# A change to a kernel

A Trainium2 kernel in raw Bass. Each change is traced through the code before it is run; then its result is given, and at the end why.

## The inputs

From the reference program:

~~~python
kernel_name = 'mk_decoder_postln_d1_seqx_r4_9b294b'
~~~

The reference program's inputs, by name, type and shape:

~~~text
x: float32 [4, 512, 256]
ctx_1024: float32 [4, 512, 256]
mask_Bx1x1xS2_ff0: float32 [4, 1, 1, 512]
L0_attn_Wq: float32 [256, 256]
L0_attn_bq: float32 [256]
L0_attn_Wk: float32 [256, 256]
L0_attn_bk: float32 [256]
L0_attn_Wv: float32 [256, 256]
L0_attn_bv: float32 [256]
L0_attn_Wg: float32 [256, 1]
L0_attn_bg: float32 [1]
L0_xattn_Wq: float32 [256, 256]
L0_xattn_bq: float32 [256]
L0_xattn_Wk: float32 [256, 256]
L0_xattn_bk: float32 [256]
L0_xattn_Wv: float32 [256, 256]
L0_xattn_bv: float32 [256]
L0_xattn_Wo: float32 [256, 256]
L0_xattn_bo: float32 [256]
L0_ffn_clip_x: float32 [1]
L0_ffn_clip_down: float32 [1]
L0_ffn_w_gate: float32 [704, 256]
L0_ffn_w_up: float32 [704, 256]
L0_ffn_w_down: float32 [256, 704]
~~~

## The kernel

This version passes the check below. Parts that the changes do not touch are left out, as marked.

~~~python
import math
from contextlib import ExitStack
import numpy as np
import concourse.bass as bass
from concourse import mybir
F32 = mybir.dt.float32
BF16 = mybir.dt.bfloat16
F16 = mybir.dt.float16
I32 = mybir.dt.int32
ALU = mybir.AluOpType
ACT = mybir.ActivationFunctionType
AX = mybir.AxisListType
P = 128
B, S, H = 4, 512, 256
NH, DH = 16, 16
I = 704
HC = H // P
CH = NH // HC
NT = S // P
GH = 4
NG = NH // GH
TG = GH * NT
VC = 32
IT = -(-I // P)
ISZ = [min(P, I - P * i) for i in range(IT)]
# ... lines 26 to 38 left out
QMAX = 127.0
MAGIC = 12582912.0
LN_SHIFT = 43
EPS = 1e-5
LOW = -3.0e38
SCALE = 1.0 / math.sqrt(DH)
FT = B * S // P
TC = B * S // 512
# ... lines 47 to 52 left out
    what, rest = task[0], task[1:]
    if what in ("q", "k"):
# ... lines 55 to 84 left out
    return job[0] in ("q", "k", "v", "wo") or job[0] == "gate" and job[2] == 0
def make_plan():
    groups = [("s", 0, g) for g in range(NG)]
# ... lines 88 to 91 left out
    def add(group=None, tasks=(), at=(), fetch=(), stacks=None):
        p1 = None if group is None else groups.index(group)
        last = steps[-1] if steps else None
        if stacks is None:
            stacks = [p1 + 1] if p1 is not None and p1 + 1 < len(groups) else []
        s = Step(p1, last and last.p1, last and last.shift, last and last.p2, list(fetch), list(stacks))
        if s.shift is not None:
            at = [(0, ("shift", s.shift)), (5, ("m", s.shift)), (6, ("load_m", s.shift))] + list(at)
        if s.norm is not None:
            at = [(2, ("last_context", s.norm)), (2, ("oT", s.norm)),
                  (4, ("norm", s.norm))] + list(at)
        for slot, job in at:
            s.items[slot].append(job)
        for lo, hi, task in tasks:
            jobs, after = expand(task), lo
            for k, job in enumerate(jobs):
                slot = max(after, min(hi, lo + k * (hi - lo + 1) // len(jobs)))
                if job[0] in BANK_JOBS:
                    near = [i for i in (LONG_SLOTS if long_job(job) else QUIET_SLOTS)
                            if slot <= i <= slot + 1 and not any(j[0] in BANK_JOBS for j in s.items[i])]
                    slot = near[0] if near else slot
                    after = min(slot + (QK_APART if job[0] in ("q", "k") else 1), TG - 1)
                s.items[slot].append(job)
                if job[0] in ("q", "k"):
                    s.items[slot] += [("middle", *job), ("low", *job)]
        for slot in range(1, TG):
            if any(job[0] in BANK_JOBS for job in s.items[slot - 1]):
                continue
            s.items[slot - 1] += [("half", *job) for job in s.items[slot] if long_job(job)]
        steps.append(s)
    add(("s", 0, 0), stacks=[2, 3], fetch=[("xT", 1)],
        tasks=[(1, 4, ("v", "s", 0)), (6, 15, ("lpB", 0))])
# ... lines 124 to 134 left out
    for b in range(2, B):
        more = b < B - 1
        add(("s", b, 0), tasks=[(1, 12, ("q", "c", b - 1)), (14, 14, ("x1bias", b - 1))], fetch=[("xT", b + 1)] if more else [])
        add(("s", b, 1), tasks=[(0, 10, ("k", "c", b - 1)), (7, 15, ("lpB", b))])
        add(("s", b, 2), tasks=[(6, 14, ("v", "c", b - 1))]
            + ([(0, 6, ("gate", b + 1)), (8, 15, ("pens", b + 1, (0,)))] if more else []))
        add(("s", b, 3), fetch=[("cT", b)] + ([] if more else [("weights", 0)]), tasks=[(0, 9, ("wo", b - 2)), (12, 15, ("ln2", b - 2))])
        if more:
            add(("c", b - 1, 0), fetch=[("xres", b)], tasks=[(0, 15, ("pens", b + 1, (1, 2)))])
            add(("c", b - 1, 1), tasks=[(2, 13, ("q", "s", b + 1)), (0, 15, ("pens", b + 1, (3,)))])
            add(("c", b - 1, 2), tasks=[(0, 10, ("k", "s", b + 1)), (8, 15, ("residual", b))])
            add(("c", b - 1, 3), at=[(0, ("ln", b + 1))], tasks=[(5, 14, ("v", "s", b + 1)), (2, 13, ("ln1", b))])
        else:
            add(("c", b - 1, 0), fetch=[("xres", b), ("weights", 1)], tasks=[(2, 13, ("k", "c", b)), (2, 15, ("wprep", 0))])
            add(("c", b - 1, 1), tasks=[(2, 15, ("wprep", 1))])
            add(("c", b - 1, 2), tasks=[(7, 10, ("residual", b)), (13, 15, ("ln1", b))])
            add(("c", b - 1, 3), tasks=[(0, 4, ("q", "c", b)), (14, 14, ("x1bias", b))])
    add(("c", B - 1, 0), fetch=[("weights", 2)])
    add(("c", B - 1, 1), at=[(13, ("v", "c", B - 1, 0))])
# ... lines 154 to 161 stand in the diff
    + [("q", "s", 0, 0), ("middle", "q", "s", 0, 0), ("low", "q", "s", 0, 0),
       ("k", "s", 0, 0), ("middle", "k", "s", 0, 0), ("low", "k", "s", 0, 0),
       ("gate", 0, 1), ("reach", 0),
       ("q", "s", 0, 1), ("middle", "q", "s", 0, 1), ("low", "q", "s", 0, 1),
       ("k", "s", 0, 1), ("middle", "k", "s", 0, 1), ("low", "k", "s", 0, 1)] \
    + expand(("pens", 0, range(NT))) + [("ln", 0), ("own_rows",)]
BANK_JOBS = ("q", "k", "v", "gate", "lpB", "x1T", "c2T", "wo", "wturn", "m", "norm")
def every_job(steps):
    return PROLOGUE + [job for s in steps for slot in s.items for job in slot]
def decoder_layer(nc, a, out):
    groups, steps = make_plan()
    every = every_job(steps)
    every_set = set(every)
    unit = {job: n for n, job in enumerate(j for j in every if j[0] in BANK_JOBS)}
    qk_at = {job: n for n, job in enumerate(j for j in every if j[0] in ("q", "k"))}
    def last_self(b):
        return groups.index(("s", b, NG - 1))
    def last_cross(b):
        return groups.index(("c", b, NG - 1))
    with ExitStack() as whole:
        def sem(name):
            return whole.enter_context(nc.semaphore(name))
        ps = whole.enter_context(nc.psum_tensor("ps", [P, 8, 512], F32))
# ... lines 185 to 188 left out
        def sb(name, shape, dt, ctx=whole):
            return ctx.enter_context(nc.sbuf_tensor(name, shape, dt))
        ident_f = sb("ident_f", [P, P], F32)
        ident_b = sb("ident_b", [P, P], BF16)
        ident_h = sb("ident_h", [P, P], F16)
        ones_f = sb("ones_f", [P, P], F32)
        x2 = sb("x2", [P, FT, H], F32)
        gateT = sb("gateT", [P, HC, I], BF16)
        upT = sb("upT", [P, HC, I], BF16)
        downT = sb("downT", [P, IT, H], BF16)
        w_scale = sb("w_scale", [P, 2 * IT + HC], F32)
        down_row = sb("down_row", [P, H], F32)
        amax = sb("amax", [P, IT + IT * TC // 2], F32)
        clips = sb("clips", [P, 2], F32)
        table_call = sb("table_call", [P, 2], F32)
        sig = sb("sig", [P, 2], F32)
        scal = sb("scal", [P, 9], F32)
# ... lines 206 to 213 left out
        W = {n: sb("w_" + n, [P, HC, H], F32, att) for n in ("qs", "ks", "vs", "qc", "kc", "vc", "o")}
# ... lines 215 to 251 left out
        x1 = sb("x1", [P, 2, NT, H], F32, att)
        x1T = sb("x1T", [P, HC, S], F32, att)
        c2T = sb("c2T", [P, HC, S], F32, att)
# ... lines 255 to 263 left out
        h_all = sb("h_all", [P, IT, B * S], F32, ffn)
        h_int = sb("h_int", [P, IT, B * S], BF16, ffn)
# ... lines 266 to 272 left out
        out_row = sb("out_row", [P, H], F32, ffn)
        ffn.close()
        loaded = {n: sem("loaded_" + n) for n in ("gate", "qk", "v", "keys", "queries", "masks", "xT", "cT", "xres0", "xres1", "mask0", "mask1")}
# ... lines 276 to 290 left out
        max_done = sem("max_done")
# ... lines 292 to 295 left out
        exp_done = sem("exp_done")
# ... lines 297 to 303 left out
        pen_made = sem("penalties_made")
        lp_made = sem("log_penalties_made")
        lp_hi_made = sem("penalty_high_parts")
        x1_made = sem("x1_made")
# ... lines 308 to 313 stand in the diff
        mask_col_made = sem("mask_columns_scaled")
        w_quantised = sem("weight_quantised")
        f_top = sem("ffn_maxima")
        f_exp = sem("clip_exp")
        table_ready = sem("silu_table_loaded")
        f_bank = sem("ffn_maxima_moved")
# ... lines 320 to 323 left out
        gu_full = sem("gate_up_products")
        silu_made = sem("silu_made")
        h_made = sem("hidden_made")
        up_made = sem("up_scaled")
# ... lines 328 to 333 stand in the diff
        y_scaled = sem("out_rows_scaled")
# ... lines 335 to 340 stand in the diff
        def bank_bf(u):
            return bank(u).bitcast(BF16)
        def before(eng, u):
            if u >= 2:
# ... lines 345 to 347 left out
        def used(eng, *units):
            for bank_no in (0, 1):
                mine = [u // 2 + 1 for u in units if u % 2 == bank_no]
                if mine:
                    eng.wait_ge(side_free[bank_no], max(mine))
        def strip(t):
            return neg_abs[:, (NT - 1 - t) * P:(NT - 1 - t) * P + S]
        def norms_of(kind, b):
            return [unit[("norm", groups.index((kind, b, g)))] for g in range(NG)]
# ... lines 357 to 363 left out
        def slots_behind(lag, late):
            lags = sorted({lag, *late.values()}, reverse=True)
            for k in range(len(slots) + lags[0]):
                s, i = slots[k] if k < len(slots) else (None, None)
                jobs = []
                for behind in lags:
                    if 0 <= k - behind < len(slots):
                        then, at = slots[k - behind]
# ... lines 372 to 388 left out
        def _(sp):
            def rows(w):
                return w.rearrange("(c p) n -> p c n", p=P)
            for what, pairs in (("gate", [(xT[:, 0, :, :], rows(a["xT"][0])), (wg[:, :], a["Wg"]), (bg[:, :], a["bg"])]),
# ... lines 393 to 395 left out
                for dst, src in pairs:
                    sp.dma_start(dst, src).then_inc(loaded[what], 16)
            def store_parts(jobs):
                for job in jobs:
                    if job[0] == "low":
                        what, kind, b, c = job[1:]
                        w = qk_at[job[1:]]
                        sp.wait_ge(parts_made[w % 2], w // 2 + 1)
                        sp.dma_start(parts_d[(what, kind)][b, c].rearrange("a d h n -> (d h) a n"),
                                     parts[:, w % 2, :, :]).then_inc(parts_stored[w % 2], 16)
            def load_stack(n):
                kind, b, g = groups[n]
                for x in "qk":
                    w = qk_at[(x, kind, b, g // 2)]
                    sp.wait_ge(parts_stored[w % 2], 16 * (w // 2 + 1))
                if n >= RING:
                    sp.wait_ge(exp_scores, TG * (n - RING + 1))
# ... lines 413 to 427 left out
            def load_weight(n):
# ... lines 429 to 433 left out
                else:
                    sp.dma_start(w_raw[n][:, 0:IT - 1, :], rows(src[0:P * (IT - 1), :])).then_inc(w_loaded[n], 16)
                    sp.dma_start(w_raw[n][0:ISZ[-1], IT - 1, :], src[P * (IT - 1):I, :]).then_inc(w_loaded[n], 16)
            def fetch(what, b):
                if what == "xT":
                    if b >= 2:
                        used(sp, *units_of(("v", "s", b - 2)))
                    sp.dma_start(xT[:, b % 2, :, :], rows(a["xT"][b])).then_inc(loaded["xT"], 16)
                elif what == "cT":
                    if b:
                        used(sp, *units_of(("v", "c", b - 1)))
                    sp.dma_start(cT[:, :, :], rows(a["cT"][b])).then_inc(loaded["cT"], 16)
                elif what == "xres":
                    if b >= 2:
                        sp.wait_ge(x2_made, b - 1)
                    sp.dma_start(x1[:, b % 2, :, :], a["x"][b].rearrange("(t p) n -> p t n", p=P))\
                        .then_inc(loaded[f"xres{b % 2}"], 16)
                elif what == "keys":
                    for dst, src in ((W["kc"][:, :, :], rows(a["Wkc"])), (W["vc"][:, :, :], rows(a["Wvc"])),
                                     (bias_v["c"][:, :], a["bvc"])):
                        sp.dma_start(dst, src).then_inc(loaded["keys"], 16)
                elif what == "queries":
                    for dst, src in ((W["qc"][:, :, :], rows(a["Wqc"])), (W["o"][:, :, :], rows(a["Wo"])),
                                     (bias_o[:, :], a["bo"])):
                        sp.dma_start(dst, src).then_inc(loaded["queries"], 16)
                elif what == "mask":
                    sp.dma_start(mask_row0[:, :], a["mask_rows"][0]).then_inc(loaded["mask0"], 16)
                elif what == "masks":
                    sp.dma_start(mask_col[:, :, :], a["mask_col"]).then_inc(loaded["masks"], 16)
                    sp.dma_start(clips[:, :], a["clips"]).then_inc(loaded["masks"], 16)
                    sp.dma_start(mask_rest[:, :, :], a["mask_rows"][1:B].rearrange("b p n -> p b n"))\
                        .then_inc(loaded["mask1"], 16)
                else:
                    n = b
                    if n == 0:
                        used(sp, *units_of(("lpB", B - 1)))
                        sp.wait_ge(lp_made, B)
                    elif n == 1:
                        used(sp, *units_of(("lpB", B - 1)))
                        sp.wait_ge(max_done, TG * (last_self(B - 1) + 1))
                    else:
                        sp.wait_ge(pv_done, NT * (last_self(B - 1) + 1))
                    load_weight(n)
            for s in steps:
                jobs = [job for slot in s.items for job in slot]
                urgent = any(("low", x, groups[n][0], groups[n][1], groups[n][2] // 2) in jobs
# ... lines 480 to 482 left out
                for n in s.stacks:
                    load_stack(n)
                for what, b in s.fetch:
                    fetch(what, b)
# ... lines 487 to 493 stand in the diff
            sp.wait_ge(out_stored[1], 16 * (TC // 2))
        @block.gpsimd
        def _(pool):
            g = nc.gpsimd
            made = 0
            def const(ins):
                nonlocal made
                made += 1
                ins.then_inc(consts, 1)
                pool.wait_ge(consts, made)
            const(g.memset(ones_f[:, :], 1.0))
# ... lines 505 to 511 left out
            const(g.memset(ident_f[:, :], 0.0))
# ... lines 513 to 527 left out
            def link(ins):
                nonlocal chain
                chain += 1
                ins.then_inc(pool_step, 1)
                pool.wait_ge(pool_step, chain)
            def multiply(n, i):
# ... lines 534 to 537 left out
                pool.wait_ge(exp_done, T + 1)
                g.tensor_tensor(probs[:, T % NP, :], probs[:, T % NP, :], penT[:, MUL_KT.index(kt), :], ALU.mult)\
                    .then_inc(pen_applied, 1)
            def shift(n):
                pool.wait_ge(max_done, TG * (n + 1))
# ... lines 543 to 551 left out
            def do(job):
# ... lines 553 to 566 left out
                elif job[0] in ("x1stats", "x2stats") and job[2] == NT - 1:
                    inverse_deviation()
                elif job[0] == "x1bias":
                    used(pool, *[unit[("x1T", job[1], c)] for c in range(HC)])
                    pool.wait_ge(loaded["queries"], 16 * 3)
                    rows = x1[:, job[1] % 2, :, :]
                    g.tensor_tensor(rows, rows, bias_o[:, :].unsqueeze(1).broadcast_to((P, NT, H)), ALU.add)\
                        .then_inc(x1_biased, 1)
            for job in PROLOGUE:
                do(job)
            for s, i, items in slots_behind(POOL_LAG, POOL_LATE):
                if s is not None and s.p2 is not None and groups[s.p2][0] == "s" and i // GH in MUL_KT:
                    multiply(s.p2, i)
                for job in items:
                    do(job)
            for n in range(IT * TC):
                if by_pool(n):
                    it, tc, m, k = n // TC, n % TC, ISZ[n // TC], pools(n)
                    pool.wait_ge(up_made, k + 1)
# ... lines 586 to 596 stand in the diff
                k = norms % 2
                g.tensor_tensor(shift_y[:, k, :], mv[:, k, :, 0], rstd[:, k, :], ALU.mult).then_inc(pool_step, 1)
                chain += 1
                pool.wait_ge(pool_step, chain)
                g.tensor_tensor(shift_y[:, k, :], shift_y[:, k, :], minus_one[:, :], ALU.mult).then_inc(shift_y_made, 1)
        @block.scalar
        def _(act):
            s_ = nc.scalar
            def copy_out(dst, src, u):
                return s_.activation(dst, src, ACT.Copy).then_inc(side_free[u % 2], 1)
            def do(job):
                what, u = job[0], unit.get(job)
                if u is not None and what not in ("v", "wo", "norm") and job != ("wturn", 2, 2):
                    full(act, u)
                if what in ("q", "k"):
# ... lines 612 to 618 left out
                    for dst in (proj[:, w % 2, :], parts[:, w % 2, 0, :]):
                        ins = s_.activation(dst, bank(u), ACT.Identity, bias=bias_qk[:, col, c:c + 1],
                                            scale=SCALE if what == "q" else 1.0)
                    ins.then_inc(side_free[u % 2], 1)
                elif what == "middle":
                    w = qk_at[job[1:]]
                    act.wait_ge(rest_made, w + 1)
                    s_.activation(parts[:, w % 2, 1, :], rest[:, :], ACT.Copy).then_inc(middle_made, 1)
# ... lines 627 to 635 left out
                elif what == "reach":
# ... lines 637 to 639 left out
                    s_.activation(reach[:, :], w_col[:, :], ACT.Exp, scale=math.log(S - 2.0)).then_inc(reach_exp, 1)
                elif what == "ln":
                    b = job[1]
                    act.wait_ge(pen_made, b + 1)
                    if b:
                        act.wait_ge(max_done, TG * (last_self(b - 1) + 1))
                        used(act, *units_of(("lpB", b - 1))[2:])
                    s_.activation(lp[:, :, :], pen[:, :, :], ACT.Ln, scale=2.0 ** LN_SHIFT).then_inc(lp_made, 1)
                elif what == "lpB":
                    b, kt = job[1:]
                    if b:
                        if kt in MUL_KT:
                            act.wait_ge(pen_applied, multiplied(last_self(b - 1), kt))
                        else:
                            act.wait_ge(exp_scores, TG * last_self(b - 1) + GH * (kt + 1))
# ... lines 655 to 657 left out
                    else:
                        s_.activation(lpT_hi[:, log_kt.index(kt), :], bank(u), ACT.Copy).then_inc(lp_hi_made, 1)
                elif what == "x1T":
                    copy_out(x1T[:, job[2], :], bank(u), u)
                elif what == "c2T":
                    copy_out(c2T[:, job[2], :], bank(u), u)
# ... lines 664 to 668 left out
                elif what == "load_m":
                    n = job[1]
                    used(act, unit[("m", n)])
                    act.dma_start(QS[SK:SM, n % RING, :, :], mT[:, :].unsqueeze(1).broadcast_to((PARTS * GH, GH, S)))\
                        .then_inc(shift_loaded, 16)
                elif what == "oT":
                    n = job[1]
                    act.wait_ge(pv_done, NT * (n + 1))
# ... lines 677 to 682 stand in the diff
                        copy_out((gateT, upT)[n][:, i, :], bank_bf(u)[:, 0:I], u)
                    elif i == 0:
                        copy_out(downT[:, 0:4, :].rearrange("p a b -> p (a b)"), bank_bf(u)[:, 0:4 * H], u)
                    elif i == 1:
                        s_.activation(downT[:, 4, :], bank_bf(u)[:, 0:H], ACT.Copy)
                        copy_out(downT[0:ISZ[5], 5, :], bank_bf(u)[0:ISZ[5], H:2 * H], u)
            def exponential(n, i):
                kind, b, g = groups[n]
                T = TG * n + i
# ... lines 692 to 696 left out
                bias = mask_col[:, b, i // GH:i // GH + 1] if kind == "c" else 0.0
                s_.activation(probs[:, T % NP, :], ps[:, EXP_BANKS[T % len(EXP_BANKS)], :], ACT.Exp, bias=bias)\
                    .then_inc(exp_done, 1)
            act.wait_ge(gate_ready, 1)
            for job in PROLOGUE:
                do(job)
            for s, i, items in slots_behind(ACT_LAG, ACT_LATE):
                if s is not None and s.p2 is not None:
# ... lines 705 to 712 stand in the diff
                act.wait_ge(xq_turned, c + 1)
                s_.activation(xqT[:, :, c * 512:(c + 1) * 512],
                              ps[:, 4 + c, :].bitcast(BF16).rearrange("p (c n) -> p c n", c=HC), ACT.Copy)\
                    .then_inc(xqT_made, 1)
            take_x(0)
            act.wait_ge(scales_made, 1)
            for n in range(IT * TC):
                it, m = n // TC, ISZ[n // TC]
                if n < TC - 1:
# ... lines 722 to 725 left out
                s_.activation(silu[0:m, n % SILUS, :], ps[0:m, 2 * (n % 4), :], ACT.Silu, scale=f_scale[0:m, it:it + 1])\
                    .then_inc(silu_made, 1)
                if by_pool(n):
                    k = pools(n)
                    if k >= 2:
# ... lines 731 to 746 stand in the diff
                for t in range(NT):
                    ins = s_.activation(y[:, tc, t, :], y[:, tc, t, :], ACT.Identity,
                                        bias=shift_y[:, k, t:t + 1], scale=rstd[:, k, t:t + 1])
                ins.then_inc(y_made, 1)
        @block.vector
        def _(dve):
# ... lines 753 to 755 left out
            def leave(ins):
                nonlocal chain
                chain += 1
                ins.then_inc(dve_step, 1)
            def settle():
                nonlocal settled
                if settled < chain:
                    dve.wait_ge(dve_step, chain)
                    settled = chain
            def link(ins):
                leave(ins)
                settle()
            def row_max(n, i):
# ... lines 769 to 772 left out
                dve.wait_ge(max_scores, TG * n + i + 1)
                v.tensor_tensor_reduce(out=unused[:, (TG * n + i) % AHEAD, :], in0=ps[:, MAX_BANKS[(TG * n + i) % AHEAD], :],
                                       in1=lp[:, t, :] if kind == "s" else mask_row(b),
                                       scale=1.0, scalar=LOW, op0=ALU.add, op1=ALU.max,
                                       accum_out=mx[:, n % 2, t, j:j + 1]).then_inc(max_done, 1)
# ... lines 778 to 789 left out
            def statistics(src, t):
                ins = v.bn_stats(stats[:, t, :], src[:, t, :])
                if t == NT - 1:
                    link(ins)
                    k = (norms[0] + 1) % 2
                    norms[0] += 1
                    for i in range(NT):
                        ins = v.bn_aggr(mv[:, k, i, :], stats[:, i, :])
                    ins.then_inc(var_made, 1)
            def normal(dst, src, t, done):
                if t == 0:
                    dve.wait_ge(rstd_made, norms[0])
                k = norms[0] % 2
                ins = v.tensor_scalar(dst, src, mv[:, k, t, 0:1], rstd[:, k, t:t + 1], ALU.subtract, ALU.mult)
                if t == NT - 1:
                    ins.then_inc(done, 1)
# ... lines 806 to 854 left out
            def round_weight(n, i):
# ... lines 856 to 858 left out
                if n < 2:
                    m = ISZ[i]
                    r, dst, inverse = w_raw[n][0:m, i, :], w_int[0:m, i, :], w_inv[0:m, i:i + 1]
                else:
                    cols = slice(i * I, (i + 1) * I)
                    r, dst, inverse = w_raws[2][:, cols], int_rows[:, cols], w_inv[:, i:i + 1]
                    dve.wait_ge(max_done, TG * len(groups))
# ... lines 866 to 871 left out
            def do(job):
# ... lines 873 to 896 left out
                elif what == "mask_col":
                    dve.wait_ge(loaded["masks"], 16 * 2)
# ... lines 899 to 904 left out
                elif what == "v":
                    w, b, i = job[1:]
                    full(dve, u)
                    if b == 0:
                        dve.wait_ge(consts, N_CONSTS)
                        dve.wait_ge(loaded["v" if w == "s" else "keys"], 16 * (2 if w == "s" else 3))
# ... lines 911 to 913 left out
                    v.tensor_tensor(V[w][:, 2 * i:2 * i + 2, :, 0:DH],
                                    bank(u).rearrange("p (t h d) -> p t h d", t=2, h=NH),
                                    bias_v[w][:, :].rearrange("p (h d) -> p h d", h=NH).unsqueeze(1)
                                    .broadcast_to((P, 2, NH, DH)), ALU.add).then_inc(side_free[u % 2], 1)
                elif what == "lpB":
# ... lines 919 to 922 left out
                    if b:
                        dve.wait_ge(exp_scores, TG * last_self(b - 1) + GH * (kt + 1))
# ... lines 925 to 927 left out
                elif what == "x1sum":
                    b, t = job[1:]
                    if t == 0:
                        dve.wait_ge(loaded[f"xres{b % 2}"], 16 * (b // 2 + 1))
                        used(dve, *norms_of("s", b))
                    row = x1[:, b % 2, t, :]
                    leave(v.tensor_tensor(row, row, ctxt["s"][:, t, :], ALU.add))
                elif what == "x1stats":
                    statistics(x1[:, job[1] % 2, :, :], job[2])
                elif what == "x1":
                    b, t = job[1:]
                    normal(x1[:, b % 2, t, :], x1[:, b % 2, t, :], t, x1_made)
                elif what == "mask":
                    dve.wait_ge(loaded[f"mask{job[1]}"], 16)
                    rows = mask_rest[:, :, :] if job[1] else mask_row0[:, :]
                    v.tensor_scalar(rows, rows, -1000000000.0, None, ALU.mult).then_inc(mask_made, 1)
                    dve.wait_ge(mask_made, job[1] + 1)
                elif what == "wo":
                    b, i = job[1:]
                    dve.wait_ge(x1_biased, b + 1)
                    full(dve, u)
# ... lines 949 to 957 stand in the diff
                    normal(x2[:, NT * b + t, :], x1[:, b % 2, t, :], t, x2_made)
                elif what == "x2max":
                    b = job[1]
                    dve.wait_ge(x2_made, b + 1)
                    v.tensor_reduce(amax[:, b:b + 1], x2[:, NT * b:NT * b + NT, :], AX.XY, ALU.max,
# ... lines 963 to 967 left out
                elif job == ("wturn", 2, 2):
                    full(dve, u)
                    v.tensor_copy(down_row[:, :], bank(u)[:, 0:H]).then_inc(side_free[u % 2], 1)
            dve.wait_ge(loaded["gate"], 16 * 3)
            v.tensor_scalar(bg[:, :], bg[:, :], -1.0, None, ALU.mult).then_inc(gate_ready, 1)
            dve.wait_ge(consts, 4)
            link(v.tensor_copy(neg_abs[:, :], dist[:, :]))
            link(v.scalar_tensor_tensor(neg_abs[:, :], neg_abs[:, :], -1.0, neg_abs[:, :], ALU.mult, ALU.min))
            dve.wait_ge(loaded["qk"], 16 * 3)
            v.tensor_scalar(bias_qk[:, 0:3:2, :], bias_qk[:, 0:3:2, :], SCALE, None, ALU.mult).then_inc(biases, 1)
            for job in PROLOGUE:
                do(job)
            v.memset(amax[:, :], 0.0)
            for s, i, items in slots_behind(DVE_LAG, DVE_LATE):
                if s is not None and s.p1 is not None:
                    row_max(s.p1, i)
# ... lines 984 to 1003 stand in the diff
                rows = slice(c * NT, (c + 1) * NT)
                link(round_to(x_round[:, rows, :], x2[:, rows, :], scal[:, 6:7]))
                v.tensor_scalar(xq[:, rows, :], x_round[:, rows, :], -MAGIC, None, ALU.add).then_inc(xq_made, 1)
            quantise_x(0)
            link(v.tensor_scalar(f_scale[:, 0:IT - 1], w_scale[:, 0:IT - 1], scal[:, 5:6], None, ALU.mult))
            m = ISZ[-1]
            link(v.tensor_scalar(f_scale[:, IT:2 * IT - 1], w_scale[:, IT:2 * IT - 1], scal[:, 5:6], None, ALU.mult))
            link(v.tensor_scalar(f_scale[0:m, IT - 1:IT], w_scale[0:m, IT - 1:IT], scal[0:m, 5:6], None, ALU.mult))
            v.tensor_scalar(f_scale[0:m, 2 * IT - 1:2 * IT], w_scale[0:m, 2 * IT - 1:2 * IT], scal[0:m, 5:6],
                            None, ALU.mult).then_inc(scales_made, 1)
            for c in range(1, TC):
                quantise_x(c)
            dve.wait_ge(scales_made, 1)
            def hidden_max(k):
                it, tc, m = 2 * k // TC, 2 * k % TC, ISZ[2 * k // TC]
                hidden(dve, 2 * k)
                hidden(dve, 2 * k + 1)
                v.tensor_reduce(amax[0:m, IT + k:IT + k + 1], h_all[0:m, it, tc * 512:(tc + 2) * 512], AX.X, ALU.max,
                                apply_absolute_value=True).then_inc(h_maxima, 1)
            for n in range(IT * TC):
                it, tc, m = n // TC, n % TC, ISZ[n // TC]
                if not by_pool(n):
                    dve.wait_ge(silu_made, n + 1)
                    v.scalar_tensor_tensor(h_all[0:m, it, tc * 512:(tc + 1) * 512], ps[0:m, 2 * (n % 4) + 1, :],
                                           f_scale[0:m, IT + it:IT + it + 1], silu[0:m, n % SILUS, :],
                                           ALU.mult, ALU.mult).then_inc(h_made, 1)
                if n % 2 and n > 1:
                    hidden_max(n // 2 - 1)
# ... lines 1032 to 1038 stand in the diff
                    h, ints = h_all[0:rows, lo:hi, cols], h_int[0:rows, lo:hi, cols]
                    ins = v.tensor_scalar(h, h, scal[0:rows, 8:9], MAGIC, ALU.mult, ALU.add)
                    if tc:
                        ins.then_inc(h_rounded, 1)
                    else:
                        link(ins)
                        link(v.tensor_scalar(ints, h, -MAGIC, -QMAX - 1.0, ALU.add, ALU.max))
                        v.tensor_scalar(ints, ints, QMAX, None, ALU.min).then_inc(h_clipped, 1)
            def clip_h(tc):
                for i, (lo, hi) in enumerate(H_GROUPS):
# ... lines 1049 to 1080 stand in the diff
            def do(job):
                half = job[0] == "half"
                if half:
                    job = job[1:]
                what, u = job[0], unit.get(job)
# ... lines 1086 to 1088 left out
                if what in ("q", "k"):
                    kind, b, c = job[1:]
                    src = (x1T if what == "q" else cT) if kind == "c" else xT[:, b % 2, :, :]
                    if src is x1T:
                        used(pe, *[unit[("x1T", b, k)] for k in range(HC)])
                        pe.wait_ge(loaded["queries"], 16 * 3)
                    elif src is cT:
                        pe.wait_ge(loaded["cT"], 16 * (b + 1))
                        pe.wait_ge(loaded["keys"], 16 * 3)
                    elif not b:
                        pe.wait_ge(loaded["qk"], 16 * 3)
                    else:
                        pe.wait_ge(loaded["xT"], 16 * b)
# ... lines 1102 to 1106 left out
                elif what == "v":
                    kind, b, i = job[1:]
                    if kind == "c":
                        pe.wait_ge(loaded["cT"], 16 * (b + 1))
                    products(u, i, cT if kind == "c" else xT[:, b % 2, :, :], W["v" + kind], halves)
                elif what == "gate":
                    b, i = job[1:]
                    if b and i == 0:
                        pe.wait_ge(loaded["xT"], 16 * b)
                    if i == 0:
                        for t in [t for h in halves for t in range(h * NT // 2, (h + 1) * NT // 2)]:
                            for k in range(HC):
                                ins = mm(bank(u)[:, t:t + 1], xT[:, b % 2, k, t * P:(t + 1) * P], wg[:, k:k + 1],
                                         start=k == 0, stop=k == HC - 1)
                    else:
                        pe.wait_ge(diagonals_made, b + 1)
                        ins = mm(bank(u), ones_f[:, :], pen_a[:, :], start=True, stop=True)
# ... lines 1124 to 1128 left out
                    src = pen if kt in MUL_KT else lp
                    turn(u, [src[:, t, kt * P:(kt + 1) * P] for t in range(NT)])
                elif what == "x1T":
                    b, c = job[1:]
                    pe.wait_ge(x1_made, b + 1)
# ... lines 1134 to 1141 stand in the diff
                    products(u, i, c2T, W["o"], halves)
                elif what == "m":
                    pe.wait_ge(shift_made, job[1] + 1)
                    for t in range(NT):
                        ins = tr(bank_bf(u)[0:PARTS * GH, t * P:(t + 1) * P],
# ... lines 1147 to 1153 left out
                elif what == "wturn":
# ... lines 1155 to 1157 left out
                    if n < 2:
                        for it in range(IT):
# ... lines 1160 to 1184 left out
            def max_tile(n, i):
# ... lines 1186 to 1188 left out
                if TG * n + i >= AHEAD:
                    pe.wait_ge(max_done, TG * n + i + 1 - AHEAD)
                mm(ps[:, MAX_BANKS[(TG * n + i) % AHEAD], :], QS[0:SK, slot, j, t * P:(t + 1) * P], KS[0:SK, slot, j, :],
                   start=True, stop=True).then_inc(max_scores, 1)
            def exp_tile(n, i):
# ... lines 1194 to 1202 left out
                if T >= len(EXP_BANKS):
                    pe.wait_ge(exp_done, T + 1 - len(EXP_BANKS))
# ... lines 1205 to 1212 left out
            def context(n, kt):
# ... lines 1214 to 1221 left out
                else:
                    pe.wait_ge(exp_done, T + GH)
# ... lines 1224 to 1227 left out
            pe.wait_ge(loaded["gate"], 16 * 3)
            for job in PROLOGUE:
                do(job)
            pe.wait_ge(loaded["v"], 16 * 2)
# ... lines 1232 to 1234 left out
            for s in steps:
                for i in range(TG):
                    if s.p1 is not None and TG * s.p1 + i + AHEAD < TG * len(groups):
                        max_tile(s.p1 + (i + AHEAD) // TG, (i + AHEAD) % TG)
                    if s.p2 is not None:
                        exp_tile(s.p2, i)
                        if i % GH == 2 and i > GH:
                            context(s.p2, i // GH - 1)
                    for job in s.items[i]:
# ... lines 1244 to 1252 stand in the diff
                for c in range(HC):
                    for t in range(NT):
                        o = (c * NT + t) * P
                        ins = tr(ps[:, 4 + n, :].bitcast(BF16)[:, o:o + P], xq[:, n * NT + t, c * P:(c + 1) * P],
# ... lines 1257 to 1259 left out
            for n in range(IT * TC):
                it, tc, m = n // TC, n % TC, ISZ[n // TC]
# ... lines 1262 to 1266 left out
                if it == 0:
                    if tc < TC - 1:
                        turn_x(tc + 1)
                    pe.wait_ge(xqT_made, tc + 1)
                for z, w in enumerate((gateT, upT)):
                    for k in range(HC):
                        ins = mm(ps[0:m, 2 * (n % 4) + z, :], w[:, k, it * P:it * P + m],
                                 xqT[:, k, tc * 512:(tc + 1) * 512], start=k == 0, stop=k == HC - 1)
# ... lines 1275 to 1288 stand in the diff
    import concourse.bacc as bacc
    from concourse.bass_utils import run_bass_kernel_spmd
    x = np.asarray(inputs["x"])
    ctx = np.asarray(inputs["ctx_1024"])
# ... lines 1293 to 1296 left out
    def on_rows(w):
        return np.broadcast_to(w, (P, w.shape[-1]))
# ... lines 1299 to 1324 left out
~~~

## The check

Each version is built for the chip and then run in the instruction-level simulator with its race detector on. The run must end, and the outputs must be finite and agree with the reference within bounds. A version can fail by a data race, a semaphore race, a deadlock, NaN or inf, wrong values, a read of memory that it has not written, or a refusal by the build. The simulator fills memory that was never written with NaN and refuses most reads of bytes that still belong to an earlier tile.

## Change 1, to the kernel above

~~~diff
--- before.py
+++ after.py
@@ -154,8 +154,10 @@
     add(("c", B - 1, 2), at=[(4, ("v", "c", B - 1, 1))], tasks=[(8, 15, ("wo", B - 2))])
     add(("c", B - 1, 3), tasks=[(4, 12, ("ln2", B - 2))])
     add(tasks=[(2, 12, ("wprep", 2))])
-    add()
-    add(tasks=[(8, 15, ("wo", B - 1)), (15, 15, ("ln2", B - 1))])
+    add(at=[(8, ("c2T", B - 1, 0)), (12, ("first_half", B - 1)), (12, ("sigmoids",))])
+    add(at=[(8, ("c2T", B - 1, 1)), (9, ("second_half", B - 1))]
+        + [(10, ("last_x1", B - 1, t)) for t in range(NT)] + [(11, ("x2stats", B - 1, t)) for t in range(NT)],
+        tasks=[(12, 12, ("ln2", B - 1))])
     return groups, steps
 PEN_OPS = 7
 PROLOGUE = [("gate", 0, 0), ("gates", 0), ("diagonals", 0)] \
@@ -308,6 +310,7 @@
         var_made = sem("variances_made")
         rstd_made = sem("inverse_deviations_made")
         x1_biased = sem("x1_biased")
+        last_wo_full = sem("last_output_projection")
         x2_made = sem("x2_made")
         x2_max = sem("x2_max_taken")
         mask_made = sem("mask_scaled")
@@ -328,6 +331,8 @@
         h_maxima = sem("hidden_maxima")
         h_pool_made = sem("hidden_made_by_gpsimd")
         h_rounded = sem("hidden_rounded")
+        h_scale_made = sem("hidden_scale_made")
+        h_rounded_act = sem("hidden_rounded_by_scalar")
         h_clipped = sem("hidden_integers_clipped")
         h_ints = sem("hidden_integers")
         down_full = sem("down_products")
@@ -335,6 +340,7 @@
         y_summed = sem("out_rows_summed")
         shift_y_made = sem("out_row_shifts_made")
         y_made = sem("out_rows_made")
+        last_y_made = sem("last_out_rows_made")
         out_stored = [sem("out_stored0"), sem("out_stored1")]
         def bank(u):
             return ps[:, SIDE_BANKS[u % 2], :]
@@ -487,7 +493,10 @@
                 if not urgent:
                     store_parts(jobs)
             for tc in range(TC):
-                sp.wait_ge(y_made, tc + 1)
+                if tc < TC - 1:
+                    sp.wait_ge(y_made, tc + 1)
+                else:
+                    sp.wait_ge(last_y_made, 1)
                 sp.dma_start(out[tc * 512:(tc + 1) * 512, :].rearrange("(t p) n -> p t n", p=P),
                              y[:, tc, :, :]).then_inc(out_stored[tc % 2], 16)
             sp.wait_ge(out_stored[0], 16 * (TC // 2))
@@ -586,11 +595,13 @@
                     g.tensor_tensor(h_all[0:m, it, tc * 512:(tc + 1) * 512], ups[0:m, k % 2, :],
                                     silu[0:m, n % SILUS, :], ALU.mult).then_inc(h_pool_made, 1)
             for tc in range(TC):
-                if tc == 0:
+                if tc < BY_POOL:
                     pool.wait_ge(y_scaled, tc + 1)
                     rows = y[:, tc, :, :]
                     g.tensor_tensor(rows, rows, x2[:, NT * tc:NT * tc + NT, :], ALU.add).then_inc(y_summed, 1)
                 inverse_deviation()
+                if tc == TC - 1:
+                    break
                 pool.wait_ge(rstd_made, norms)
                 if tc >= 2:
                     pool.wait_ge(y_made, tc - 1)
@@ -677,6 +688,9 @@
                     if n:
                         full(act, unit[("norm", n - 1)])
                     s_.activation(oT[:, :], ps[:, PV_BANK, :], ACT.Copy).then_inc(o_copied, 1)
+                elif what == "sigmoids":
+                    act.wait_ge(loaded["masks"], 16 * 2)
+                    s_.activation(sig[:, :], clips[:, :], ACT.Exp, scale=-1.0).then_inc(f_exp, 1)
                 elif what == "wturn":
                     n, i = job[1:]
                     if n < 2:
@@ -705,8 +719,6 @@
                     exponential(s.p2, i)
                 for job in items:
                     do(job)
-            act.wait_ge(loaded["masks"], 16 * 2)
-            s_.activation(sig[:, :], clips[:, :], ACT.Exp, scale=-1.0).then_inc(f_exp, 1)
             act.wait_ge(f_exp, 1)
             s_.activation(table_call[:, :], clips[:, :], ACT.Silu).then_inc(table_ready, 1)
             def take_x(c):
@@ -731,16 +743,25 @@
                         act.wait_ge(h_pool_made, k - 1)
                     s_.activation(ups[0:m, k % 2, :], ps[0:m, 2 * (n % 4) + 1, :], ACT.Copy,
                                   scale=f_scale[0:m, IT + it:IT + it + 1]).then_inc(up_made, 1)
-            def integers(tc):
+            def integers(tc, made, n):
                 cols = slice(tc * 512, (tc + 1) * 512)
                 for i, (lo, hi) in enumerate(H_GROUPS):
                     m = ISZ[lo]
-                    act.wait_ge(h_rounded, len(H_GROUPS) * (tc - 1) + i + 1)
+                    act.wait_ge(made, n + i + 1)
                     s_.activation(h_int[0:m, lo:hi, cols], h_all[0:m, lo:hi, cols], ACT.Copy, bias=-MAGIC)\
                         .then_inc(h_ints, 1)
-            for tc in range(1, TC):
-                integers(tc)
-            for tc in range(TC):
+            def rounded(tc):
+                for lo, hi in H_GROUPS:
+                    m, cols = ISZ[lo], slice(tc * 512, (tc + 1) * 512)
+                    s_.activation(h_all[0:m, lo:hi, cols], h_all[0:m, lo:hi, cols], ACT.Copy, bias=MAGIC,
+                                  scale=scal[0:m, 8:9]).then_inc(h_rounded_act, 1)
+            act.wait_ge(h_scale_made, 1)
+            rounded(1)
+            integers(1, h_rounded_act, 0)
+            integers(2, h_rounded, 0)
+            rounded(3)
+            integers(3, h_rounded_act, len(H_GROUPS))
+            for tc in range(TC - 1):
                 act.wait_ge(shift_y_made, tc + 1)
                 act.wait_ge(rstd_made, B * 2 + tc + 1)
                 k = (2 * B + tc + 1) % 2
@@ -949,9 +970,22 @@
                     rows = x1[:, b % 2, 2 * i:2 * i + 2, :]
                     v.tensor_tensor(rows, bank(u).rearrange("p (t n) -> p t n", t=2), rows, ALU.add)\
                         .then_inc(side_free[u % 2], 1)
+                elif what == "last_x1":
+                    b, t = job[1:]
+                    if t == 0:
+                        dve.wait_ge(x1_biased, b + 1)
+                    dve.wait_ge(last_wo_full, t + 1)
+                    leave(v.tensor_tensor(x1[:, b % 2, t, :], ps[:, t, 0:H], x1[:, b % 2, t, :], ALU.add))
+                elif what == "sigmoids":
+                    dve.wait_ge(f_exp, 1)
+                    link(v.tensor_scalar(sig[:, :], sig[:, :], 1.0, None, ALU.add))
+                    leave(v.reciprocal(sig[:, :], sig[:, :]))
                 elif what == "x2stats":
                     b, t = job[1:]
-                    used(dve, *[unit[("wo", b, i)] for i in range(NT // 2)])
+                    if b < B - 1:
+                        used(dve, *[unit[("wo", b, i)] for i in range(NT // 2)])
+                    elif t == 0:
+                        settle()
                     statistics(x1[:, b % 2, :, :], t)
                 elif what == "x2":
                     b, t = job[1:]
@@ -984,20 +1018,15 @@
                 for job in items:
                     do(job)
             def whole_max(cols, which, dst):
-                link(v.tensor_reduce(scal[:, 0:1], amax[:, cols], AX.X, ALU.max))
-                v.tensor_copy(scal[:, 1:2], scal[:, 0:1]).then_inc(f_top, 1)
+                v.tensor_reduce(scal[:, 0:1], amax[:, cols], AX.X, ALU.max).then_inc(f_top, 1)
                 dve.wait_ge(f_bank, 2 * which + 1)
                 link(v.tensor_reduce(scal[0:1, 2:3], ps[0:1, 6, 0:P], AX.X, ALU.max))
-                link(v.tensor_scalar(scal[0:1, 3:4], scal[0:1, 2:3], sig[0:1, which:which + 1], 1.0 / QMAX,
-                                     ALU.mult, ALU.mult))
-                v.tensor_copy(scal[0:1, 4:5], scal[0:1, 3:4]).then_inc(f_top, 1)
+                v.tensor_scalar(scal[0:1, 3:4], scal[0:1, 2:3], sig[0:1, which:which + 1], 1.0 / QMAX,
+                                ALU.mult, ALU.mult).then_inc(f_top, 1)
                 dve.wait_ge(f_bank, 2 * which + 2)
-                link(v.tensor_copy(scal[:, dst:dst + 1], ps[:, 7, 0:1]))
-                link(v.reciprocal(scal[:, dst + 1:dst + 2], scal[:, dst:dst + 1]))
+                leave(v.tensor_copy(scal[:, dst:dst + 1], ps[:, 7, 0:1]))
+                link(v.reciprocal(scal[:, dst + 1:dst + 2], ps[:, 7, 0:1]))
             settle()
-            dve.wait_ge(f_exp, 1)
-            link(v.tensor_scalar(sig[:, :], sig[:, :], 1.0, None, ALU.add))
-            link(v.reciprocal(sig[:, :], sig[:, :]))
             dve.wait_ge(x2_max, B)
             whole_max(slice(0, B), 0, 5)
             def quantise_x(c):
@@ -1032,7 +1061,7 @@
             hidden_max(IT * TC // 2 - 1)
             dve.wait_ge(h_maxima, IT * TC // 2)
             whole_max(slice(IT, IT + IT * TC // 2), 1, 7)
-            link(v.tensor_scalar(out_row[:, :], down_row[:, :], scal[:, 7:8], None, ALU.mult))
+            v.tensor_scalar(out_row[:, :], down_row[:, :], scal[:, 7:8], None, ALU.mult).then_inc(h_scale_made, 1)
             def round_h(tc):
                 for lo, hi in H_GROUPS:
                     rows, cols = ISZ[lo], slice(tc * 512, (tc + 1) * 512)
@@ -1049,32 +1078,37 @@
                     ints = h_int[0:ISZ[lo], lo:hi, tc * 512:(tc + 1) * 512]
                     dve.wait_ge(h_ints, len(H_GROUPS) * (tc - 1) + i + 1)
                     v.tensor_scalar(ints, ints, -QMAX - 1.0, QMAX, ALU.max, ALU.min).then_inc(h_clipped, 1)
-            round_h(0)
-            round_h(1)
-            clip_h(1)
-            round_h(2)
-            for tc in range(TC):
+            def scale_rows(tc):
                 dve.wait_ge(down_full, tc + 1)
-                rows = y[:, tc, :, :]
-                ins = v.tensor_tensor(rows, ps[:, 2 * tc:2 * tc + 2, :].rearrange("p a (b n) -> p (a b) n", b=2),
-                                      out_row[:, :].unsqueeze(1).broadcast_to((P, NT, H)), ALU.mult)
-                if tc == 0:
-                    ins.then_inc(y_scaled, 1)
+                o = ps[:, 0:NT, 0:H] if tc == 0 \
+                    else ps[:, DOWN_BANKS[tc]:DOWN_BANKS[tc] + 2, :].rearrange("p a (b n) -> p (a b) n", b=2)
+                return v.tensor_tensor(y[:, tc, :, :], o, out_row[:, :].unsqueeze(1).broadcast_to((P, NT, H)), ALU.mult)
+            def row_statistics(tc):
+                if tc < BY_POOL:
+                    dve.wait_ge(y_summed, tc + 1)
                 else:
-                    link(ins)
-                    link(v.tensor_tensor(rows, rows, x2[:, NT * tc:NT * tc + NT, :], ALU.add))
-                if tc + 2 < TC:
-                    clip_h(tc + 2)
-                if tc + 3 < TC:
-                    round_h(tc + 3)
-                if tc == 0:
-                    dve.wait_ge(y_summed, 1)
-                else:
+                    link(v.tensor_tensor(y[:, tc, :, :], y[:, tc, :, :], x2[:, NT * tc:NT * tc + NT, :], ALU.add))
+                if tc:
                     dve.wait_ge(var_made, 2 * B + tc)
                 if tc >= 2:
                     dve.wait_ge(y_made, tc - 1)
                 for t in range(NT):
-                    statistics(rows, t)
+                    statistics(y[:, tc, :, :], t)
+            round_h(0)
+            clip_h(1)
+            round_h(2)
+            dve.wait_ge(h_scale_made, 1)
+            scale_rows(0).then_inc(y_scaled, 1)
+            clip_h(2)
+            row_statistics(0)
+            scale_rows(1).then_inc(y_scaled, 1)
+            clip_h(3)
+            row_statistics(1)
+            for tc in range(2, TC):
+                link(scale_rows(tc))
+                row_statistics(tc)
+            for t in range(NT):
+                normal(y[:, TC - 1, t, :], y[:, TC - 1, t, :], t, last_y_made)
         @block.tensor
         def _(pe):
             mm, tr = nc.tensor.matmul, nc.tensor.transpose
@@ -1134,8 +1168,23 @@
                     turn(u, [x1[:, b % 2, t, c * P:(c + 1) * P] for t in range(NT)])
                 elif what == "c2T":
                     b, c = job[1:]
-                    used(pe, *norms_of("c", b))
+                    used(pe, *norms_of("c", b)[c * NG // HC:(c + 1) * NG // HC])
                     turn(u, [ctxt["c"][:, t, c * P:(c + 1) * P] for t in range(NT)])
+                elif what == "first_half":
+                    b = job[1]
+                    used(pe, unit[("c2T", b, 0)])
+                    pe.wait_ge(max_done, TG * len(groups))
+                    for t in range(NT - 1):
+                        mm(ps[:, t, 0:H], c2T[:, 0, t * P:(t + 1) * P], W["o"][:, 0, :], start=True, stop=False)
+                elif what == "second_half":
+                    b = job[1]
+                    used(pe, unit[("c2T", b, 1)])
+                    for t in range(NT):
+                        if t == NT - 1:
+                            pe.wait_ge(exp_done, TG * len(groups))
+                            mm(ps[:, t, 0:H], c2T[:, 0, t * P:(t + 1) * P], W["o"][:, 0, :], start=True, stop=False)
+                        mm(ps[:, t, 0:H], c2T[:, 1, t * P:(t + 1) * P], W["o"][:, 1, :], start=False, stop=True)\
+                            .then_inc(last_wo_full, 1)
                 elif what == "wo":
                     b, i = job[1:]
                     used(pe, *[unit[("c2T", b, c)] for c in range(HC)])
@@ -1244,9 +1293,9 @@
                         do(job)
             def move_max(which):
                 pe.wait_ge(f_top, 2 * which + 1)
-                tr(ps[0:1, 6, 0:P], scal[:, 1:2], ident_f[:, :]).then_inc(f_bank, 1)
+                tr(ps[0:1, 6, 0:P], scal[:, 0:1], ident_f[:, :]).then_inc(f_bank, 1)
                 pe.wait_ge(f_top, 2 * which + 2)
-                mm(ps[:, 7, 0:1], ones_f[0:1, :], scal[0:1, 4:5], start=True, stop=True).then_inc(f_bank, 1)
+                mm(ps[:, 7, 0:1], ones_f[0:1, :], scal[0:1, 3:4], start=True, stop=True).then_inc(f_bank, 1)
             move_max(0)
             def turn_x(n):
                 pe.wait_ge(xq_made, n + 1)
@@ -1275,14 +1324,27 @@
                 ins.then_inc(gu_full, 1)
             move_max(1)
             for tc in range(TC):
+                if tc == 0:
+                    for i, (lo, hi) in enumerate(H_GROUPS):
+                        pe.wait_ge(h_clipped, i + 1)
+                        for q in range(NT):
+                            for it in range(lo, hi):
+                                ins = mm(ps[:, q, 0:H], h_int[0:ISZ[it], it, q * P:(q + 1) * P], downT[0:ISZ[it], it, :],
+                                         start=it == 0, stop=it == IT - 1)
+                    ins.then_inc(down_full, 1)
+                    continue
                 pe.wait_ge(h_clipped, len(H_GROUPS) * (tc + 1))
+                if tc == TC - 1:
+                    pe.wait_ge(y_scaled, 1)
                 for q in range(NT):
-                    o = ps[:, 2 * tc + q // 2, (q % 2) * H:(q % 2 + 1) * H]
+                    o = ps[:, DOWN_BANKS[tc] + q // 2, (q % 2) * H:(q % 2 + 1) * H]
                     for it in range(IT):
                         m = ISZ[it]
                         col = (NT * tc + q) * P
                         ins = mm(o, h_int[0:m, it, col:col + P], downT[0:m, it, :], start=it == 0, stop=it == IT - 1)
                 ins.then_inc(down_full, 1)
+BY_POOL = 2
+DOWN_BANKS = (0, 4, 6, 0)
 H_GROUPS = ((0, 3), (3, IT - 1), (IT - 1, IT))
 N_CONSTS = 12 + PARTS
 def kernel(**inputs):
~~~

### Trace

1. The hunks in order.
   - Plan: the last two `add` calls get explicit jobs: `c2T` 0 and 1, `first_half`, `sigmoids`, `second_half`, `last_x1`, `x2stats`. `("wo", B-1)` goes; `("ln2", B-1)` stays.
   - New semaphores: `last_wo_full`, `h_scale_made`, `h_rounded_act`, `last_y_made`.
   - SP: the last store waits `last_y_made`.
   - Pool: adds x2 for tc 0 and 1, and leaves its loop at tc 3 after `inverse_deviation()`.
   - ACT: `sigmoids` becomes a job; rounding of tc 1 and 3 is added; row output runs over TC-1.
   - DVE: `last_x1`, `sigmoids`, a shorter `whole_max`, a reordered tail, a final `normal`.
   - PE: partial norm wait for `c2T`, the two halves in banks 0-3, `move_max` operands, `DOWN_BANKS`.

2. Does the step pipeline reach the new jobs in the right order? `Step(p1, last.p1, last.shift, last.p2)` gives shift, p2 and norm one step apart. With L the step of the last group G-1, L+1 shifts it, L+2 has p2 = G-1 and norm = G-2 at slot 4, and L+3 has norm = G-1 at slot 4. `c2T` 0 sits in L+2 slot 8 and needs `norms_of("c", b)[0:2]`, groups G-4 and G-3, normed in L and L+1. Four groups of 64 columns make H = 256, so columns 0:128 are exactly those two groups. `c2T` 1 in L+3 slot 8 needs G-2 and G-1, both before it. Unit numbers come from the same item order that PE walks. The reads are covered.

3. Is `c2T[:, 0, :]` overwritten while `("wo", B-2)` still reads it? Those matmuls precede the transposes on PE, and ACT copies only after `full(act, u)`. The Trainium skill states that matmuls start and complete in program order, so the old reads are over.

4. Can `first_half` hang? It waits `max_done >= TG * len(groups)` at L+2 slot 12. The last `max_tile` is issued in L or earlier, and DVE's last `row_max` belongs to L slot 15, before any DVE job of L+2. `second_half` waits `exp_done >= TG * len(groups)` in L+3 slot 9; the last exp tile is issued in L+2 slot 15, and context 3 and norm come at slots 2 to 4 of L+3. PE has already issued what ACT needs. No cycle.

5. Are banks 0-3 free? The two waits say banks 0-2 are score banks for the maxima and bank 3 an exponential bank, but `MAX_BANKS` and `EXP_BANKS` are in left-out lines. Exp tiles of slots 13-15 run between the halves, so bank 0, 1 or 2 among `EXP_BANKS` would break the sums. Nothing printed shows that; five banks remain beside two side banks and one PV bank, which fits three plus two.

6. Accumulation: `first_half` has start=True in banks 0, 1, 2, and `second_half` adds with start=False; bank 3 gets both there. One group per bank, so no start clears another group's bits. `last_wo_full` reaches 1..4 in t order; DVE waits t+1 and reads bank t while PE writes later banks. `x1_biased >= B` is waited at t = 0; `x1bias` for B-1 is in the plan's else branch.

7. `last_x1` uses `leave`; `x2stats` with b = B-1 calls `settle()` at t = 0, so the rows have landed. Could `ln2` expand to a second set of `x2stats`? `expand` is left out. The replaced `("wo", B-1)` may have carried them: other batches have only `wo` and `ln2`. The constants `2 * B + tc` need exactly one norm per x2; the printed lines do not contradict that.

8. `sigmoids`: ACT waits `masks` 32, which counts `mask_col` and `clips`, and increments `f_exp`; DVE waits it, links the add, leaves the reciprocal, and the later `settle()` precedes `whole_max`. `act.wait_ge(f_exp, 1)` stays before the table call. Every removed wait is replaced.

9. `whole_max`: f_top is 1 after the reduce, 2 after the scaling; the second call gives 3 and 4. PE reads `scal[:, 0:1]` and `scal[0:1, 3:4]`, the very outputs that increment. Overwriting column 0 in the second call follows f_bank. The reciprocal reads `ps[:, 7, 0:1]`, one PSUM input, legal on VectorE; `link` settles the copy as well. `amax` is complete by `x2_max` and `h_maxima`. Side banks 6 and 7, if so placed, were released to PE by `used` in both halves.

10. ACT rounding. `h_scale_made` comes after the linked reciprocal, so `scal[0:m, 8:9]` is there; it also follows `h_maxima`, so `hidden_max` has read h_all. `rounded(1)` gives `h_rounded_act` 1..3, waited as 0+i+1. `integers(2, h_rounded, 0)` needs 1..3, and only `round_h(2)` increments `h_rounded`, since tc 0 takes the other branch. `rounded(3)` gives 4..6, waited as 3+i+1. DVE works on tc 0 and 2, ACT on 1 and 3: disjoint columns. Copy takes a pointer scale in `ups` and an immediate bias in `integers`; the skill says scale and bias are each an immediate or a pointer, with one fused rounding. At most a tie changes.

11. h_clipped counts: `round_h(0)` 3, `clip_h(1)` 6, `clip_h(2)` 9, `clip_h(3)` 12. h_ints is 3, 6, 9 from ACT alone, matching `len(H_GROUPS) * (tc - 1) + i + 1`. PE waits 1..3, then 6, 9, 12.

12. Down banks. tc 0 interleaves its it-groups over banks 0-3, one group per bank. tc 1 uses 4, 5 and tc 2 uses 6, 7, where each q finishes before the next start, so a cleared bit harms nothing. Bank 7's read by `whole_max` was linked before `h_clipped`. tc 3 reuses 0, 1 after `y_scaled >= 1`, the read of banks 0-3 by `scale_rows(0)`. Shapes are [P, 4, 256] both ways.

13. Tail cycle? DVE order: scale 0, clip 2, stats 0, scale 1, clip 3, stats 1. scale 1 needs down_full 2, which needs only h_clipped 6. Stats 1 waits `y_summed` 2; Pool gets there after var_made 2B+1 from stats 0. Stats 2 waits y_made 1, stats 3 waits y_made 2; ACT makes these after integers(3), which depends only on `h_rounded` and itself. It moves forward.

14. Buffers by parity: norm 2B+4 shares mv and rstd with 2B+2, whose users end at y_made 2, waited before. Final `normal` waits rstd_made = norms[0] = 2B+4, which Pool's `inverse_deviation()` supplies before `break`. `last_y_made` gets 1 and SP waits 1; y_made gets 3, SP needs 3. `out_row` is read only after `h_scale_made`.

15. Weighing: no fault follows from the printed lines. The riskiest access is PE writing banks 0-3 while the last exponentials run, closed by `pe.wait_ge(max_done, TG * len(groups))` and `pe.wait_ge(exp_done, TG * len(groups))` if the bank constants are as those waits imply. The unseen `expand` and bank tuples are the remaining doubt. The forecast is a pass.

Verdict before the run: it passes the check (chance of passing: 82 in 100).

### Result

The version passed the check.

## Why change 1 passed

A near version failed with a semaphore race:

~~~text
SemaphoreRace: DVE (I-5395) increments semaphore 185:out_rows_made from 3 to 4 and is not ordered after SP (I-459)'s wait for it >= 3, which can be met by Activation (I-3303) (incremented it to 3) and also by this update: on hardware the wait may pass after either.
~~~

From that version to this one:

~~~diff
--- before.py
+++ after.py
@@ -341,4 +341,5 @@
         shift_y_made = sem("out_row_shifts_made")
         y_made = sem("out_rows_made")
+        last_y_made = sem("last_out_rows_made")
         out_stored = [sem("out_stored0"), sem("out_stored1")]
         def bank(u):
@@ -493,5 +494,8 @@
                     store_parts(jobs)
             for tc in range(TC):
-                sp.wait_ge(y_made, tc + 1)
+                if tc < TC - 1:
+                    sp.wait_ge(y_made, tc + 1)
+                else:
+                    sp.wait_ge(last_y_made, 1)
                 sp.dma_start(out[tc * 512:(tc + 1) * 512, :].rearrange("(t p) n -> p t n", p=P),
                              y[:, tc, :, :]).then_inc(out_stored[tc % 2], 16)
@@ -1105,5 +1109,5 @@
                 row_statistics(tc)
             for t in range(NT):
-                normal(y[:, TC - 1, t, :], y[:, TC - 1, t, :], t, y_made)
+                normal(y[:, TC - 1, t, :], y[:, TC - 1, t, :], t, last_y_made)
         @block.tensor
         def _(pe):
~~~

The easiest place to break was the last output tile, which moves from Activation to DVE.

In this version Activation alone increments `y_made`, in `for tc in range(TC - 1)`, so it ends at 3. DVE's `normal(y[:, TC - 1, t, :], ..., last_y_made)` increments its own semaphore once, and SP waits for it with `sp.wait_ge(last_y_made, 1)`.

The near version passed `y_made` to that `normal`, with SP still waiting `y_made, tc + 1`. DVE's last wait on `y_made` is `tc - 1` = 2 at tc 3, and its last `rstd_made` wait concerns tile 3's own statistics. Neither orders it after Activation's third increment or after SP's wait for 3.

That is the message's pair: Activation's increment to 3 and DVE's increment "from 3 to 4" can both meet SP's wait `>= 3`. If DVE came first, SP could store tile 2 before Activation had finished it.

The rule comes from the message: a wait must not be one that an unordered update from another engine can also meet. The separate semaphore gives each wait one producer. The rounding, which the two engines now divide, has separate counts in the same way: DVE increments `h_rounded` and Activation `h_rounded_act`.

On a chip. No chip run of this version is shown, and a pass in the simulator leaves that open.

The trace in hindsight. The forecast was right. Step 14 decided the near fault's place, but only by counts ("y_made gets 3, SP needs 3"); it did not say that two engines' unordered increments on one count would race.

Step 9 is false in "released to PE by `used` in both halves": only norm G-1 is printed between the two `c2T` units, so they share a parity and those waits cover one side bank. The other is covered by `used` in `c2T`, on norm G-1.

Step 13 is false in "depends only on `h_rounded` and itself": `integers(3)` waits `h_rounded_act`, and Activation also waits `h_scale_made` first.

Steps 5 and 7 rested on left-out bank constants and `expand`; the pass settles both doubts for the simulator.

To carry over. When the last trip of a loop moves to another engine, check whether its completion still increments the shared semaphore: unless that increment is ordered after each earlier wait or after the increments which that wait counted, it needs its own semaphore.
